# A change to a kernel

A Trainium2 kernel in raw Bass for eight cores. Each change is traced through the code before it is run; then its result is given, and at the end why.

## The inputs

From the reference program:

~~~python
kernel_name = 'mk_prb_d1_jaxref_1024_6d8bc7'
~~~

The reference program's inputs, by name, type and shape, before any split over the cores:

~~~text
L0_attn_x: float32 [8, 4096, 1024]
L0_attn_Wq: float32 [1024, 1024]
L0_attn_Wk: float32 [1024, 1024]
L0_attn_Wv: float32 [1024, 1024]
L0_attn_Wf: float32 [1024, 256]
L0_attn_g_norm_w: float32 [256]
L0_attn_Wo: float32 [1024, 1024]
L0_ffn_W_r: float32 [1024, 1024]
L0_ffn_W_k: float32 [1024, 1024]
L0_ffn_W_v: float32 [1024, 1024]
L0_ffn_mu_r: float32 [1024]
L0_ffn_mu_k: float32 [1024]
~~~

## The kernel

This version passes the check below. Parts that the changes do not touch are left out, as marked.

~~~python
import contextlib
import numpy as np
import ml_dtypes
import concourse.bass as bass
import concourse.mybir as mybir
from concourse.bass_utils import run_bass_kernel_spmd
F32 = mybir.dt.float32
BF16 = mybir.dt.bfloat16
AF = mybir.ActivationFunctionType
ALU = mybir.AluOpType
AX = mybir.AxisListType.X
# ... lines 12 to 20 stand in the diff
    "v_mixr", "v_mixk",
    "v_pt",
    "v_PtT",
    "v_bm",
    "v_G",
# ... lines 26 to 31 stand in the diff
    "v_hilo",
    "v_Sp",
# ... lines 34 to 42 left out
    "t_q", "t_k", "t_r", "t_v", "t_kf", "t_vf", "t_wo", "t_f", "t_d",
    "t_A", "t_ST", "t_lg", "t_hk", "t_hv", "t_PtT", "t_B", "t_o", "t_xT",
)
# ... lines 46 to 59 stand in the diff
class Waits:
    def __init__(self, engine):
        self.engine, self.seen = engine, {}
    def wait_ge(self, sem, value):
        if value > self.seen.get(sem, 0):
            self.seen[sem] = value
            self.engine.wait_ge(sem, value)
def build_program(T=4096):
    nc = bass.Bass("TRN2", target_bir_lowering=False, dynamic_dma_scratch_size=4096)
    NCH = T // 128
    NS = T // 256
    x_d = nc.dram_tensor("x", [T, 1024], F32, kind="ExternalInput").ap()
    w_d = {nm: nc.dram_tensor(nm, [1024, 1024], F32, kind="ExternalInput").ap()
           for nm in ("wq", "wk", "wv", "wo", "wrt", "wkt", "wvt")}
    w_d["wf"] = nc.dram_tensor("wf", [1024, 256], F32, kind="ExternalInput").ap()
    mur_d = nc.dram_tensor("mur", [128, 8], F32, kind="ExternalInput").ap()
    muk_d = nc.dram_tensor("muk", [128, 8], F32, kind="ExternalInput").ap()
    gnw_d = nc.dram_tensor("gnw", [256], F32, kind="ExternalInput").ap()
    identb_d = nc.dram_tensor("identb", [128, 128], BF16, kind="ExternalInput").ap()
    mask4_d = nc.dram_tensor("mask4", [128, 512], BF16, kind="ExternalInput").ap()
# ... lines 80 to 83 left out
    with es:
        def sb(name, shape, dt):
            return es.enter_context(nc.sbuf_tensor(name, shape, dt))
        def ps(name, shape, dt=F32):
            return es.enter_context(nc.psum_tensor(name, shape, dt))
        w_sb = {nm: sb(nm + "_sb", [128, 8192], BF16)
                for nm in ("wq", "wk", "wv", "wo", "wrt", "wkt", "wvt")}
        w_sb["wf"] = sb("wf_sb", [128, 2048], BF16)
        identb = sb("identb_sb", [128, 128], BF16)
        mask4 = sb("mask4_sb", [128, 512], BF16)
        utri = sb("utri_sb", [128, 128], BF16)
        mur = sb("mur_sb", [128, 8], F32)
        muk = sb("muk_sb", [128, 8], F32)
        gn = sb("gn_sb", [128, 256], F32)
        c_eps = sb("c_eps", [128, 1], F32)
        c_one = sb("c_one", [128, 1], F32)
        xnT = [sb("xnT0", [128, 8 * 272], BF16), sb("xnT1", [128, 8 * 272], BF16)]
# ... lines 101 to 108 stand in the diff
        xb = [sb("xb0", [128, 1024], F32), sb("xb1", [128, 1024], F32)]
        F_sb = [sb("F0", [128, 1024], F32), sb("F1", [128, 1024], F32)]
        t_r = sb("t_r", [128, 2048], F32)
        krelu = [sb("krelu0", [128, 512], BF16), sb("krelu1", [128, 512], BF16)]
# ... lines 113 to 122 left out
        kT = sb("kT", [128, 2048], BF16)
# ... lines 124 to 133 left out
        o_bf = [sb("o_bf0", [128, 1024], BF16), sb("o_bf1", [128, 1024], BF16)]
        oT = [sb("oT0", [128, 1024], BF16), sb("oT1", [128, 1024], BF16)]
# ... lines 136 to 139 left out
        rs = sb("rs", [128, 8], F32)
# ... lines 141 to 145 left out
        ssm = sb("ssm", [128, 8], F32)
        negmax = sb("negmax", [128, 2], F32)
        pD = [ps("pD0", [128, 512]), ps("pD1", [128, 512]), ps("pD2", [128, 512])]
        pA = ps("pA", [128, 512])
        pL = ps("pL", [128, 512])
        pO = [ps("pO0", [128, 512]), ps("pO1", [128, 512])]
        pT = ps("pT", [128, 1024], BF16)
        S = {n: es.enter_context(nc.semaphore(n)) for n in SEMS}
# ... lines 154 to 159 stand in the diff
        def _(e):
            w = Waits(e)
# ... lines 162 to 167 stand in the diff
                w.wait_ge(S["s_lam"], s + 1)
                e.dma_start(out=row_d[s % 2:s % 2 + 1, :], in_=lam[127:128, :]).then_inc(S["d_row"], 16)
# ... lines 170 to 174 left out
                e.dma_start(out=letc[:, (s % 2) * 4:(s % 2) * 4 + 4],
                            in_=row_d[s % 2, :].rearrange("(a p) -> p a", p=128),
                            allow_slow_non_contiguous=True).then_inc(S["d_letc"], 16)
            def store(c):
                w.wait_ge(S["v_wo"], 2 * c + 2)
                e.dma_start(out=out_d[c * 128:(c + 1) * 128, :], in_=F_sb[c % 2][:]).then_inc(
                    S["d_out%d" % (c % 2)], 16)
            def tokens_by_feature(c):
# ... lines 183 to 188 stand in the diff
            def out_by_feature(c):
# ... lines 190 to 222 stand in the diff
            store(2 * NS - 1)
            w.wait_ge(S["d_out0"], 16 * NS)
            w.wait_ge(S["d_out1"], 16 * NS)
        @blk.gpsimd
        def _(e):
            w = Waits(e)
            def load_w(nm):
                e.dma_start(out=w_sb[nm][:].rearrange("p (i c) -> p i c", i=8),
                            in_=w_d[nm].rearrange("(i p) c -> p i c", p=128)).then_inc(S["d_" + nm], 16)
# ... lines 232 to 240 stand in the diff
                                    op0=ALU.add, op1=ALU.mult).then_inc(S["g_xn"], 1)
            def square(s, g):
# ... lines 243 to 248 stand in the diff
                j = c % 2
# ... lines 250 to 272 stand in the diff
        def _(e):
            w = Waits(e)
            def free_bank(kind, i):
# ... lines 276 to 279 left out
            def by_feature(kind, s, g, wt, src):
# ... lines 281 to 287 left out
                m.then_inc(S["t_" + kind], 1)
            def by_token(kind, i, h2, wt, src, ready=None):
                free_bank(kind, i)
                bank = bank_of(kind, i)
                for d in range(8):
                    if ready is not None:
                        w.wait_ge(ready[0], ready[1] + d // 2 + 1)
                    m = e.matmul(out=bank[:], lhsT=src(d),
                                 rhs=wt[:, d * 1024 + h2 * 512:d * 1024 + h2 * 512 + 512],
# ... lines 297 to 306 stand in the diff
                by_feature("k", s, g, w_sb["wk"], lambda d: xnT3[s % 2][:, d, 16:272])
            def r(s, g):
                w.wait_ge(S["d_wrt"], 16)
# ... lines 310 to 316 stand in the diff
                by_token("v", 4 * s + g, g % 2, w_sb["wv"],
                         lambda d: xnT3[s % 2][:, d, 16 + j * 128:144 + j * 128])
# ... lines 319 to 325 stand in the diff
                by_token("vf", 4 * s + g, g % 2, w_sb["wvt"],
                         lambda d: kact[:, d * 256 + j * 128:d * 256 + j * 128 + 128],
                         ready=(S["g_kact"], 4 * s))
            def wo(c, h2):
                w.wait_ge(S["d_wo"], 16)
                w.wait_ge(S["d_oT%d" % (c % 2)], 16 * (c // 2 + 1))
                by_token("wo", 2 * c + h2, h2, w_sb["wo"],
                         lambda d: oT[c % 2][:, d * 128:(d + 1) * 128])
            def gates(s):
                w.wait_ge(S["d_wf"], 16)
# ... lines 336 to 342 left out
                m.then_inc(S["t_f"], 1)
            def decays(s):
                w.wait_ge(S["s_e"], s + 1)
                w.wait_ge(S["v_hilo"], s + 1)
                e.matmul(out=pL[:], lhsT=utri[:], rhs=l_hi[:], start=True, stop=False)
                e.matmul(out=pL[:], lhsT=utri[:], rhs=l_lo[:], start=False, stop=True).then_inc(S["t_d"], 1)
            def scores(c):
                s, j = c // 2, c % 2
                w.wait_ge(S["s_k"], 4 * s + 4)
# ... lines 352 to 354 left out
                    w.wait_ge(S["v_am"], c)
# ... lines 356 to 367 stand in the diff
                                    identity=identb[:])
                m.then_inc(S["t_ST"], 1)
            def logits(c):
# ... lines 371 to 378 left out
                for h in range(4):
                    lg = pL[:, j * 256 + h * 64:j * 256 + h * 64 + 64]
                    e.matmul(out=lg, lhsT=Am[j][:, h * 128:(h + 1) * 128],
# ... lines 382 to 394 stand in the diff
                for h in range(4):
                    for ii in (0, 1):
# ... lines 397 to 401 left out
                for h in range(4):
# ... lines 403 to 409 stand in the diff
                s, j = c // 2, c % 2
# ... lines 411 to 413 left out
                for n in (0, 1):
                    m = e.transpose(out=pT[:, n * 128:(n + 1) * 128], in_=Pt[j][:, n * 128:(n + 1) * 128],
                                    identity=identb[:])
                m.then_inc(S["t_PtT"], 1)
            def token_weights(c):
# ... lines 419 to 430 left out
            def read_out(c):
# ... lines 432 to 438 left out
                    w.wait_ge(S["v_Gv"], 2 * c + 2)
# ... lines 440 to 476 stand in the diff
                    r(s, g)
                gates(s)
# ... lines 479 to 481 left out
                v(s, 2)
# ... lines 483 to 496 stand in the diff
                kf(s, 3)
                weights_by_slot(c0)
# ... lines 499 to 507 left out
            last = NCH - 1
# ... lines 509 to 522 left out
        def _(e):
            w = Waits(e)
            step = [0]
            def seq(inst):
                step[0] += 1
                inst.then_inc(S["v_seq"], 1)
            def after():
                w.wait_ge(S["v_seq"], step[0])
            def norm_stats(s):
                w.wait_ge(S["g_xn"], 2 * s)
# ... lines 533 to 544 left out
            def weights(c):
                s, j = c // 2, c % 2
                w.wait_ge(S["s_sme"], c + 1)
                w.wait_ge(S["t_PtT"], c - 1)
                e.tensor_tensor(out=Pt[j][:], in0=sm_e[j], in1=lam[:, j * 256:(j + 1) * 256],
                                op=ALU.mult).then_inc(S["v_pt"], 1)
# ... lines 551 to 559 left out
            def mask_b(c):
                w.wait_ge(S["t_B"], c + 1)
                w.wait_ge(S["t_o"], 2 * c)
                e.scalar_tensor_tensor(out=Bm[:], in0=pA[:], scalar=-1.0, in1=mask4[:],
                                       op0=ALU.mult, op1=ALU.mult).then_inc(S["v_bm"], 1)
            def mask_a(c):
                j = c % 2
                w.wait_ge(S["t_A"], c + 1)
                w.wait_ge(S["t_lg"], c - 1)
                e.scalar_tensor_tensor(out=Am[j][:], in0=pA[:], scalar=-SCALE, in1=mask4[:],
                                       op0=ALU.mult, op1=ALU.mult).then_inc(S["v_am"], 1)
            def key_state(c):
                w.wait_ge(S["t_hk"], c + 1)
                w.wait_ge(S["v_Hbf"], c)
                e.tensor_tensor(out=G[:], in0=pO[0][:], in1=G[:], op=ALU.add).then_inc(S["v_G"], 1)
            def key_decay(c):
# ... lines 576 to 582 left out
                w.wait_ge(S["t_lg"], c + 1)
# ... lines 584 to 587 left out
            def value_state(c):
                s = c // 2
                w.wait_ge(S["t_hv"], c + 1)
                w.wait_ge(S["v_Hv"], 2 * c)
                w.wait_ge(S["d_letc"], 16 * ((c - 1) // 2 + 1))
# ... lines 593 to 597 left out
            def value_state_bf(c):
                s = c // 2
                w.wait_ge(S["t_o"], 2 * c + 2)
                w.wait_ge(S["d_letc"], 16 * (s + 1))
                w.wait_ge(S["v_Gv"], 2 * c + 2)
                for n in (0, 1):
                    half = slice(n * 256, (n + 1) * 256)
# ... lines 605 to 607 left out
            def weight_sums(c):
                j = c % 2
                w.wait_ge(S["s_sme"], c + 1)
# ... lines 611 to 627 stand in the diff
            def normalize_out(c):
                j = c % 2
                for h in range(4):
                    hs = slice(h * 256, (h + 1) * 256)
                    e.scalar_tensor_tensor(out=o_bf[j][:, hs], in0=o_bf[j][:, hs],
# ... lines 633 to 642 stand in the diff
                after()
            def mix_r(s, tiles):
                w.wait_ge(S["t_r"], 4 * s)
                for i in tiles:
                    b = i * 256
                    m = e.scalar_tensor_tensor(out=xr[:, b:b + 256], in0=xk[:, b:b + 256],
# ... lines 649 to 654 stand in the diff
                    b = i * 256
                    e.scalar_tensor_tensor(out=xk[:, b:b + 256], in0=xk[:, b:b + 256],
                                           scalar=muk[:, i:i + 1], in1=xnT3[s % 2][:, i, 15:271],
                                           op0=ALU.mult, op1=ALU.add).then_inc(S["v_mixk"], 1)
                w.wait_ge(S["v_mixk"], 9 * s + 8)
                e.tensor_copy(out=xnT3[1 - s % 2][:, :, 15], in_=xnT3[s % 2][:, :, 271]).then_inc(S["v_mixk"], 1)
            def split_log(s):
# ... lines 662 to 667 left out
            def slots(s):
                w.wait_ge(S["s_lam"], s + 1)
                w.wait_ge(S["s_gate"], s + 1)
                w.wait_ge(S["t_hv"], 2 * s)
                e.scalar_tensor_tensor(out=Sp[:], in0=t_e[:], scalar=1.0, in1=linv[:],
                                       op0=ALU.subtract, op1=ALU.mult).then_inc(S["v_Sp"], 1)
            def slots_by_slot(s):
                w.wait_ge(S["t_ST"], s + 1)
                w.wait_ge(S["t_B"], 2 * s)
                e.tensor_copy(out=ST[:], in_=pT[:, 0:512]).then_inc(S["v_ST"], 1)
            def logits(c):
                s, j = c // 2, c % 2
                w.wait_ge(S["t_lg"], c + 1)
# ... lines 681 to 683 left out
                e.tensor_tensor(out=sm_lg, in0=pL[:, j * 256:(j + 1) * 256],
                                in1=lam[:, j * 256:(j + 1) * 256], op=ALU.mult).then_inc(S["v_lg"], 1)
# ... lines 686 to 688 left out
            def gated_ffn(s, g):
                n = 4 * s + g
# ... lines 691 to 697 stand in the diff
                j = c % 2
                f = F_sb[j][:, h2 * 512:(h2 + 1) * 512]
                w.wait_ge(S["t_wo"], 2 * c + h2 + 1)
                w.wait_ge(S["d_F%d" % j], 16 * (c // 2 + 1))
                e.tensor_tensor(out=f, in0=bank_of("wo", 2 * c + h2)[:], in1=f, op=ALU.add
                                ).then_inc(S["v_wo"], 1)
            def halve_wvt():
                for h2 in (0, 1):
                    w.wait_ge(S["d_wvt%d" % h2], 16)
# ... lines 707 to 710 left out
            for t, val in ((c_eps, EPS), (c_one, 1.0), (letc, 0.0), (G, 0.0), (Gv, 0.0), (Hbf, 0.0),
                           (Hv, 0.0), (PtTz[0], 0.0), (PtTz[1], 0.0)):
                seq(e.memset(t[:], val))
            seq(e.memset(xnT3[0][:, :, 15], 0.0))
# ... lines 715 to 765 stand in the diff
                    key_decay(c0)
                    gated_ffn(s, 1)
                    logits(c1)
                    value_state_bf(c0)
# ... lines 770 to 776 stand in the diff
            logits(c1)
            gated_ffn(NS - 1, 0)
# ... lines 779 to 797 left out
        def _(e):
            w = Waits(e)
            step = [0]
            def seq(inst):
                step[0] += 1
                inst.then_inc(S["s_seq"], 1)
            def after():
                w.wait_ge(S["s_seq"], step[0])
            def norm_rstd(s):
                w.wait_ge(S["v_init"], 1)
                w.wait_ge(S["v_ln"], s + 1)
                w.wait_ge(S["g_xn"], 2 * s)
                seq(e.activation(out=lnr[:], in_=mv[:].rearrange("p (j n) -> p j n", j=2)[:, :, 1],
                                 func=AF.Ln, bias=c_eps[:, 0:1]))
                after()
# ... lines 813 to 848 stand in the diff
                w.wait_ge(S["s_l"], s + 1)
                e.activation(out=t_e[:], in_=t_l[:], func=AF.Exp, scale=-0.125).then_inc(S["s_gate"], 1)
            def decays(s):
                w.wait_ge(S["t_d"], s + 1)
                w.wait_ge(S["v_pt"], 2 * s)
                w.wait_ge(S["d_row"], 16 * s)
                seq(e.activation(out=lam[:], in_=pL[:], func=AF.Exp))
                e.activation(out=linv[:], in_=pL[:], func=AF.Exp, scale=-1.0).then_inc(S["s_lam"], 1)
            def softmax_exp(c):
                j = c % 2
                w.wait_ge(S["v_max"], c + 1)
                w.wait_ge(S["v_pt"], c - 1)
                e.activation(out=sm_e[j], in_=sm_lg, func=AF.Exp, bias=negmax[:, j:j + 1]
                             ).then_inc(S["s_sme"], 1)
# ... lines 863 to 868 stand in the diff
                           ).then_inc(S["s_ocp"], 1)
# ... lines 870 to 914 stand in the diff
                v(s, 2)
                decays(s)
# ... lines 917 to 926 left out
            last = NCH - 1
# ... lines 928 to 968 left out
~~~

## The check

Each version is built for the chip and then run in the instruction-level simulator with its race detector on. The run must end, and the outputs must be finite and agree with the reference within bounds. A version can fail by a data race, a semaphore race, a deadlock, NaN or inf, wrong values, a read of memory that it has not written, or a refusal by the build. The simulator fills memory that was never written with NaN and refuses most reads of bytes that still belong to an earlier tile.

## Change 1, to the kernel above

~~~diff
--- before.py
+++ after.py
@@ -12,9 +12,9 @@
 EPS = 1e-5
 SCALE = 0.0625
 SEMS = (
-    "d_const", "d_x0", "d_x1", "d_F0", "d_F1", "d_out0", "d_out1",
+    "d_id", "d_const", "d_x0", "d_x1", "d_F0", "d_F1", "d_out0", "d_out1",
     "d_row", "d_lbc", "d_letc", "d_kT", "d_xT0", "d_xT1", "d_oT0", "d_oT1",
-    "d_wq", "d_wk", "d_wrt", "d_wf", "d_wv", "d_wkt", "d_wvt0", "d_wvt1", "d_wo",
+    "d_wq0", "d_wq1", "d_wk", "d_wrt", "d_wf", "d_wv", "d_wkt", "d_wvt0", "d_wvt1", "d_wo",
     "v_seq",
     "v_init",
     "v_ln",
@@ -26,6 +26,7 @@
     "v_Hbf",
     "v_Gv",
     "v_Hv",
+    "v_rs",
     "v_v3",
     "v_osc",
     "v_am",
@@ -46,14 +47,23 @@
 EVAC = {"q": "s_q", "k": "s_k", "r": "s_r", "v": "s_v", "kf": "s_kf", "vf": "v_vf", "wo": "v_wo"}
 def dense_order(ns):
     order = []
-    for s in range(ns):
+    for kind in ("q", "k", "q", "k", "r"):
+        t = sum(1 for o in order if o[0] == kind)
+        order += [(kind, t + g) for g in range(4)]
+    order += [("r", 4 + g) for g in range(4)]
+    order += [("v", g) for g in range(7)]
+    order += [("kf", g) for g in range(4)]
+    order += [("v", 7)]
+    order += [("vf", g) for g in range(4)]
+    order += [("kf", 4 + g) for g in range(4)]
+    order += [("wo", g) for g in range(4)]
+    order += [("vf", 4 + g) for g in range(4)]
+    for s in range(2, ns):
+        p = 4 * (s - 1)
         for kind in ("q", "k", "r"):
             order += [(kind, 4 * s + g) for g in range(4)]
-        p = 4 * (s - 1)
         order += [("v", 4 * s), ("v", 4 * s + 1), ("v", 4 * s + 2), ("kf", 4 * s)]
-        order += [("wo", p), ("wo", p + 1)] if s else []
-        order += [("kf", 4 * s + 1)]
-        order += [("wo", p + 2), ("wo", p + 3)] if s else []
+        order += [("wo", p), ("wo", p + 1), ("kf", 4 * s + 1), ("wo", p + 2), ("wo", p + 3)]
         order += [("kf", 4 * s + 2), ("kf", 4 * s + 3), ("v", 4 * s + 3)]
         order += [("vf", 4 * s + g) for g in range(4)]
     return order + [("wo", 4 * (ns - 1) + g) for g in range(4)]
@@ -101,8 +111,8 @@
         xnT3 = [t[:].rearrange("p (i t) -> p i t", i=8) for t in xnT]
         xr = sb("xr", [128, 2048], BF16)
         xk = sb("xk", [128, 2048], BF16)
-        q_sb = sb("q_sb", [128, 2048], BF16)
-        k_sb = sb("k_sb", [128, 2048], BF16)
+        q_buf = sb("q_sb", [128, 2048], BF16)
+        k_buf = sb("k_sb", [128, 2048], BF16)
         v_sb = sb("v_sb", [128, 2048], BF16)
         kact = sb("kact", [128, 2048], BF16)
         xn_bf = sb("xn_bf", [128, 2048], BF16)
@@ -154,6 +164,21 @@
         blk = es.enter_context(nc.Block())
         ORDER = dense_order(NS)
         PLACE = {kg: n for n, kg in enumerate(ORDER)}
+        q_first = F_sb[1][:].bitcast(BF16)
+        def q_cols(s, a, n):
+            return q_buf[:, a:a + n] if s else q_first[:, a:a + n]
+        def k_cols(s, a, n):
+            return k_buf[:, a:a + n] if s else oT[a // 1024][:, a % 1024:a % 1024 + n]
+        def r_cols(s, g):
+            return t_r[:, g * 512:g * 512 + 512] if s else xb[g // 2][:, g % 2 * 512:g % 2 * 512 + 512]
+        def v_of(s):
+            return v_sb if s else xn_bf
+        def xr_of(s):
+            return kact if s == 1 else xr
+        def xk_of(s):
+            return xr if s == 1 else xk
+        def rms_before(s):
+            return s + (s > 0)
         def bank_of(kind, i):
             return pD[PLACE[kind, i] % 3]
         @blk.sync
@@ -162,6 +187,8 @@
             def load_x(s):
                 for j in (0, 1):
                     w.wait_ge(S["g_xn"], 2 * (s - 1) + j + 1)
+                    if s == 2:
+                        w.wait_ge(S["v_vf"], 2 * j + 2)
                     c = 2 * s + j
                     e.dma_start(out=xb[j][:], in_=x_d[c * 128:(c + 1) * 128, :]).then_inc(S["d_x%d" % j], 16)
             def last_gates(s):
@@ -183,6 +210,7 @@
                 s, j = c // 2, c % 2
                 w.wait_ge(S["g_xn"], c + 1)
                 w.wait_ge(S["t_v"], 4 * (s - 1))
+                w.wait_ge(S["t_f"], s - 1)
                 w.wait_ge(S["v_mixk"], 9 * (s - 1))
                 e.dma_start_transpose(out=xnT3[s % 2][:, :, 16 + j * 128:144 + j * 128],
                                       in_=xn_bf[:, j * 1024:(j + 1) * 1024]).then_inc(S["d_xT%d" % j], 16)
@@ -190,33 +218,35 @@
                 j = c % 2
                 w.wait_ge(S["v_osc"], 4 * c + 4)
                 w.wait_ge(S["t_wo"], 2 * (c - 1))
+                w.wait_ge(S["t_A"], 2)
+                w.wait_ge(S["t_xT"], 6)
                 e.dma_start_transpose(out=oT[j][:].rearrange("p (i t) -> p i t", i=8), in_=o_bf[j][:]
                                       ).then_inc(S["d_oT%d" % j], 16)
             load_x(0)
-            for csrc, cdst in [(identb_d, identb), (mur_d, mur), (muk_d, muk), (mask4_d, mask4),
+            e.dma_start(out=identb[:], in_=identb_d).then_inc(S["d_id"], 16)
+            for csrc, cdst in [(mur_d, mur), (muk_d, muk), (mask4_d, mask4),
                                (utri_d, utri), (gnw_d.partition_broadcast(128), gn)]:
                 e.dma_start(out=cdst[:], in_=csrc).then_inc(S["d_const"], 16)
-            w.wait_ge(S["d_wq"], 16)
             load_x(1)
             def keys_by_token(s):
                 w.wait_ge(S["s_k"], 4 * s + 4)
                 w.wait_ge(S["t_hk"], 2 * s)
-                e.dma_start_transpose(out=kT[:].rearrange("p (n f) -> p n f", n=16), in_=k_sb[:]
+                e.dma_start_transpose(out=kT[:].rearrange("p (n f) -> p n f", n=16), in_=k_buf[:]
                                       ).then_inc(S["d_kT"], 16)
-            for s in range(NS):
+            last_gates(0)
+            load_x(2)
+            for s in range(1, NS):
                 keys_by_token(s)
-                if s > 0:
-                    out_by_feature(2 * s - 2)
-                    out_by_feature(2 * s - 1)
-                if s + 1 < NS:
+                out_by_feature(2 * s - 2)
+                out_by_feature(2 * s - 1)
+                if s < NS - 1:
                     tokens_by_feature(2 * s + 2)
                     tokens_by_feature(2 * s + 3)
                 if s + 2 < NS:
                     load_x(s + 2)
                 last_gates(s)
-                if s > 0:
-                    store(2 * s - 2)
-                    store(2 * s - 1)
+                store(2 * s - 2)
+                store(2 * s - 1)
             out_by_feature(2 * NS - 2)
             out_by_feature(2 * NS - 1)
             store(2 * NS - 2)
@@ -232,9 +262,12 @@
             def normalize(s):
                 w.wait_ge(S["s_rstd"], s + 1)
                 for j in (0, 1):
-                    w.wait_ge(S["d_xT%d" % j], 16 * (s - 1))
+                    w.wait_ge(S["d_xT%d" % j], 16 * (s - 2))
                     if s == 1:
                         w.wait_ge(S["t_xT"], j + 1)
+                    if s == 2:
+                        w.wait_ge(S["t_o"], 4)
+                        w.wait_ge(S["t_hv"], 2)
                     w.wait_ge(S["d_x%d" % j], 16 * (s + 1))
                     e.tensor_scalar(out=xn_bf[:, j * 1024:(j + 1) * 1024], in0=xb[j][:],
                                     scalar1=negm[:, j:j + 1], scalar2=lnr[:, j:j + 1],
@@ -243,6 +276,7 @@
                 n = 4 * s + g
                 w.wait_ge(S["s_kf"], n + 1)
                 w.wait_ge(S["t_vf"], 4 * s)
+                w.wait_ge(S["t_r"], 8)
                 e.tensor_tensor(out=kact[:, g * 512:(g + 1) * 512], in0=krelu[n % 2][:],
                                 in1=krelu[n % 2][:], op=ALU.mult).then_inc(S["g_kact"], 1)
             def add_x(c):
@@ -250,23 +284,27 @@
                 w.wait_ge(S["v_vf"], 2 * c + 2)
                 e.dma_start(out=F_sb[j][:], in_=x_d[c * 128:(c + 1) * 128, :], accum_op=ALU.add
                             ).then_inc(S["d_F%d" % j], 16)
-            load_w("wq")
+            def load_half(nm, h2):
+                half = slice(h2 * 512, (h2 + 1) * 512)
+                e.dma_start(out=w_sb[nm][:].rearrange("p (i c) -> p i c", i=8)[:, :, half],
+                            in_=w_d[nm].rearrange("(i p) c -> p i c", p=128)[:, :, half]
+                            ).then_inc(S["d_%s%d" % (nm, h2)], 16)
+            load_half("wq", 0)
+            load_half("wq", 1)
             normalize(0)
-            for nm in ("wk", "wrt", "wf", "wv", "wkt"):
+            load_w("wk")
+            load_w("wrt")
+            normalize(1)
+            for nm in ("wf", "wv", "wkt"):
                 load_w(nm)
-            for h2 in (0, 1):
-                half = slice(h2 * 512, (h2 + 1) * 512)
-                e.dma_start(out=w_sb["wvt"][:].rearrange("p (i c) -> p i c", i=8)[:, :, half],
-                            in_=w_d["wvt"].rearrange("(i p) c -> p i c", p=128)[:, :, half]
-                            ).then_inc(S["d_wvt%d" % h2], 16)
+            load_half("wvt", 0)
+            load_half("wvt", 1)
+            load_w("wo")
             for s in range(NS):
-                if s + 1 < NS:
+                if 0 < s < NS - 1:
                     normalize(s + 1)
                 for g in range(4):
                     square(s, g)
-                if s == 0:
-                    w.wait_ge(S["d_letc"], 16)
-                    load_w("wo")
                 add_x(2 * s)
                 add_x(2 * s + 1)
         @blk.tensor
@@ -297,10 +335,10 @@
                                  start=(d == 0), stop=(d == 7))
                 m.then_inc(S["t_" + kind], 1)
             def q(s, g):
-                w.wait_ge(S["d_wq"], 16)
-                w.wait_ge(S["s_xT"], 2)
-                w.wait_ge(S["d_xT0"], 16 * s)
-                w.wait_ge(S["d_xT1"], 16 * s)
+                w.wait_ge(S["d_wq%d" % (g // 2)], 16)
+                w.wait_ge(S["s_xT"], min(2 * s + 2, 4))
+                w.wait_ge(S["d_xT0"], 16 * (s - 1))
+                w.wait_ge(S["d_xT1"], 16 * (s - 1))
                 by_feature("q", s, g, w_sb["wq"], lambda d: xnT3[s % 2][:, d, 16:272])
             def k(s, g):
                 w.wait_ge(S["d_wk"], 16)
@@ -310,7 +348,7 @@
                 w.wait_ge(S["v_mixr"], 8 * s + 8)
                 j = g // 2
                 by_token("r", 4 * s + g, g % 2, w_sb["wrt"],
-                         lambda d: xr[:, d * 256 + j * 128:d * 256 + j * 128 + 128])
+                         lambda d: xr_of(s)[:, d * 256 + j * 128:d * 256 + j * 128 + 128])
             def v(s, g):
                 w.wait_ge(S["d_wv"], 16)
                 j = g // 2
@@ -319,7 +357,7 @@
             def kf(s, g):
                 w.wait_ge(S["d_wkt"], 16)
                 w.wait_ge(S["v_mixk"], 9 * s + 8)
-                by_feature("kf", s, g, w_sb["wkt"], lambda d: xk[:, d * 256:(d + 1) * 256])
+                by_feature("kf", s, g, w_sb["wkt"], lambda d: xk_of(s)[:, d * 256:(d + 1) * 256])
             def vf(s, g):
                 w.wait_ge(S["v_wvt"], 2 * (g % 2) + 2)
                 j = g // 2
@@ -356,12 +394,12 @@
                 for h in range(4):
                     for ii in (0, 1):
                         o = (2 * h + ii) * 256 + j * 128
-                        m = e.matmul(out=pA[:, h * 128:(h + 1) * 128], lhsT=k_sb[:, o:o + 128],
-                                     rhs=q_sb[:, o:o + 128], start=(ii == 0), stop=(ii == 1))
+                        m = e.matmul(out=pA[:, h * 128:(h + 1) * 128], lhsT=k_cols(s, o, 128),
+                                     rhs=q_cols(s, o, 128), start=(ii == 0), stop=(ii == 1))
                 m.then_inc(S["t_A"], 1)
             def slots_by_slot(s):
                 w.wait_ge(S["v_PtT"], 4 * s)
-                w.wait_ge(S["s_xT"], 2)
+                w.wait_ge(S["s_xT"], 6)
                 w.wait_ge(S["v_Sp"], s + 1)
                 for n in range(4):
                     m = e.transpose(out=pT[:, n * 128:(n + 1) * 128], in_=Sp[:, n * 128:(n + 1) * 128],
@@ -382,13 +420,14 @@
                              rhs=Sp[:, j * 256 + h * 64:j * 256 + h * 64 + 64], start=True, stop=False)
                     for ii in (0, 1):
                         o = (2 * h + ii) * 256 + j * 128
-                        m = e.matmul(out=lg, lhsT=q_sb[:, o:o + 128],
+                        m = e.matmul(out=lg, lhsT=q_cols(s, o, 128),
                                      rhs=Hbf[:, (ii * 4 + h) * 64:(ii * 4 + h) * 64 + 64],
                                      start=False, stop=(ii == 1))
                 m.then_inc(S["t_lg"], 1)
             def updates(c):
                 s, j = c // 2, c % 2
-                w.wait_ge(S["d_kT"], 16 * (s + 1))
+                w.wait_ge(S["s_xT"], 6)
+                w.wait_ge(S["d_kT"], 16 * s)
                 w.wait_ge(S["v_Sp"], s + 1)
                 w.wait_ge(S["s_v"], 4 * s + 2 * j + 2)
                 w.wait_ge(S["s_ocp"], 2 * c)
@@ -403,7 +442,7 @@
                     p = (h % 2) * 64
                     m = e.matmul(out=pO[1][p:p + 64, (h // 2) * 256:(h // 2) * 256 + 256],
                                  lhsT=Sp[:, j * 256 + h * 64:j * 256 + h * 64 + 64],
-                                 rhs=v_sb[:, j * 1024 + h * 256:j * 1024 + h * 256 + 256],
+                                 rhs=v_of(s)[:, j * 1024 + h * 256:j * 1024 + h * 256 + 256],
                                  start=True, stop=True)
                 m.then_inc(S["t_hv"], 1)
             def weights_by_slot(c):
@@ -440,37 +479,109 @@
                 for h in range(4):
                     region = pO[h // 2][:, (h % 2) * 256:(h % 2) * 256 + 256]
                     e.matmul(out=region, lhsT=Bm[:, h * 128:(h + 1) * 128],
-                             rhs=v_sb[:, j * 1024 + h * 256:j * 1024 + h * 256 + 256],
+                             rhs=v_of(s)[:, j * 1024 + h * 256:j * 1024 + h * 256 + 256],
                              start=True, stop=False)
                     m = e.matmul(out=region, lhsT=PtTz[j][:, h * 128:(h + 1) * 128],
                                  rhs=Hv[:, (h // 2) * 256:(h // 2) * 256 + 256], start=False, stop=True)
                     if h % 2 == 1:
                         m.then_inc(S["t_o"], 1)
             def first_tokens(c):
-                w.wait_ge(S["d_const"], 16 * 6)
+                w.wait_ge(S["d_id"], 16)
                 w.wait_ge(S["g_xn"], c + 1)
                 w.wait_ge(S["s_xT"], c)
                 for i in range(8):
                     m = e.transpose(out=pT[:, i * 128:(i + 1) * 128],
-                                    in_=xn_bf[:, c * 1024 + i * 128:c * 1024 + i * 128 + 128],
+                                    in_=xn_bf[:, c % 2 * 1024 + i * 128:c % 2 * 1024 + i * 128 + 128],
                                     identity=identb[:])
+                m.then_inc(S["t_xT"], 1)
+            def first_keys(n):
+                w.wait_ge(S["s_k"], 2 * n + 2)
+                w.wait_ge(S["s_xT"], 4 + n)
+                for i in range(8):
+                    m = e.transpose(out=pT[:, i * 128:(i + 1) * 128],
+                                    in_=k_cols(0, n * 1024 + i * 128, 128), identity=identb[:])
                 m.then_inc(S["t_xT"], 1)
             first_tokens(0)
             first_tokens(1)
-            for s in range(NS):
-                c0, c1, old = 2 * s, 2 * s + 1, s > 0
+            for g in range(4):
+                q(0, g)
+            for g in range(4):
+                k(0, g)
+            first_tokens(2)
+            first_tokens(3)
+            q(1, 0)
+            first_keys(0)
+            q(1, 1)
+            first_keys(1)
+            q(1, 2)
+            q(1, 3)
+            for g in range(4):
+                k(1, g)
+            for s in (0, 1):
+                for g in range(4):
+                    r(s, g)
+            gates(0)
+            scores(0)
+            for g in range(4):
+                v(0, g)
+            decays(0)
+            scores(1)
+            for g in range(3):
+                v(1, g)
+            slots_by_slot(0)
+            kf(0, 0)
+            kf(0, 1)
+            logits(0)
+            updates(0)
+            kf(0, 2)
+            kf(0, 3)
+            weights_by_slot(0)
+            v(1, 3)
+            vf(0, 0)
+            token_weights(0)
+            vf(0, 1)
+            read_out(0)
+            logits(1)
+            vf(0, 2)
+            vf(0, 3)
+            updates(1)
+            weights_by_slot(1)
+            gates(1)
+            token_weights(1)
+            kf(1, 0)
+            read_out(1)
+            kf(1, 1)
+            scores(2)
+            kf(1, 2)
+            decays(1)
+            scores(3)
+            kf(1, 3)
+            slots_by_slot(1)
+            wo(0, 0)
+            wo(0, 1)
+            logits(2)
+            updates(2)
+            wo(1, 0)
+            wo(1, 1)
+            weights_by_slot(2)
+            vf(1, 0)
+            token_weights(2)
+            vf(1, 1)
+            read_out(2)
+            logits(3)
+            vf(1, 2)
+            vf(1, 3)
+            for s in range(2, NS):
+                c0, c1 = 2 * s, 2 * s + 1
                 q(s, 0)
-                if old:
-                    updates(c0 - 1)
-                    weights_by_slot(c0 - 1)
+                updates(c0 - 1)
+                weights_by_slot(c0 - 1)
                 q(s, 1)
                 q(s, 2)
-                if old:
-                    token_weights(c0 - 1)
+                token_weights(c0 - 1)
                 q(s, 3)
                 k(s, 0)
-                if old:
-                    read_out(c0 - 1)
+                read_out(c0 - 1)
                 for g in (1, 2, 3):
                     k(s, g)
                 for g in range(4):
@@ -483,14 +594,12 @@
                 decays(s)
                 scores(c1)
                 kf(s, 0)
-                if old:
-                    wo(c0 - 2, 0)
-                    wo(c0 - 2, 1)
+                wo(c0 - 2, 0)
+                wo(c0 - 2, 1)
                 slots_by_slot(s)
                 kf(s, 1)
-                if old:
-                    wo(c0 - 1, 0)
-                    wo(c0 - 1, 1)
+                wo(c0 - 1, 0)
+                wo(c0 - 1, 1)
                 logits(c0)
                 updates(c0)
                 kf(s, 2)
@@ -611,17 +720,17 @@
                 seq(e.reduce_sum(out=ssm[:, 4 * j:4 * j + 4],
                                  in_=sm_e[j].rearrange("p (h m) -> p h m", h=4), axis=AX))
                 after()
-                seq(e.reciprocal(out=rs[:, 4 * j:4 * j + 4], in_=ssm[:, 4 * j:4 * j + 4]))
+                e.reciprocal(out=rs[:, 4 * j:4 * j + 4], in_=ssm[:, 4 * j:4 * j + 4]).then_inc(S["v_rs"], 1)
             def mean_squares(s, cols=slice(0, 8)):
-                after()
+                w.wait_ge(S["v_rs"], 2 * s + cols.stop // 4)
                 seq(e.tensor_tensor(out=v2[:, cols], in0=rs[:, cols], in1=rs[:, cols], op=ALU.mult))
                 after()
                 w.wait_ge(S["s_ssq"], 8 * s + cols.stop)
-                w.wait_ge(S["s_rms"], s)
+                w.wait_ge(S["s_rms"], rms_before(s))
                 e.tensor_tensor(out=v3[:, cols], in0=ssq[:, cols], in1=v2[:, cols], op=ALU.mult
                                 ).then_inc(S["v_v3"], 1)
             def out_scale(s, cols=slice(0, 8)):
-                w.wait_ge(S["s_rms"], s + 1 + cols.start // 4)
+                w.wait_ge(S["s_rms"], rms_before(s) + 1 + cols.start // 4)
                 w.wait_ge(S["v_osc"], 8 * s)
                 seq(e.tensor_tensor(out=osc[:, cols], in0=rstd[:, cols], in1=rs[:, cols], op=ALU.mult))
                 after()
@@ -633,10 +742,11 @@
                                            scalar=osc[:, 4 * j + h:4 * j + h + 1], in1=gn[:],
                                            op0=ALU.mult, op1=ALU.mult).then_inc(S["v_osc"], 1)
             def mix_difference(s):
-                w.wait_ge(S["s_xT"], 2)
-                w.wait_ge(S["d_xT0"], 16 * s)
-                w.wait_ge(S["d_xT1"], 16 * s)
+                w.wait_ge(S["s_xT"], min(2 * s + 2, 4))
+                w.wait_ge(S["d_xT0"], 16 * (s - 1))
+                w.wait_ge(S["d_xT1"], 16 * (s - 1))
                 w.wait_ge(S["t_kf"], 4 * s)
+                w.wait_ge(S["s_ssq"], min(8 * s, 8))
                 seq(e.tensor_tensor(out=xk[:].rearrange("p (i t) -> p i t", i=8),
                                     in0=xnT3[s % 2][:, :, 16:272], in1=xnT3[s % 2][:, :, 15:271],
                                     op=ALU.subtract))
@@ -649,6 +759,27 @@
                                                scalar=mur[:, i:i + 1], in1=xnT3[s % 2][:, i, 15:271],
                                                op0=ALU.mult, op1=ALU.add)
                     m.then_inc(S["v_mixr"], 1)
+            def mix_second():
+                w.wait_ge(S["s_xT"], 4)
+                w.wait_ge(S["v_mixk"], 9)
+                for n in (0, 1):
+                    t = slice(4 * n, 4 * n + 4)
+                    seq(e.tensor_tensor(out=o_bf[n][:].rearrange("p (i t) -> p i t", i=4),
+                                        in0=xnT3[1][:, t, 16:272], in1=xnT3[1][:, t, 15:271],
+                                        op=ALU.subtract))
+                after()
+                for i in range(8):
+                    b = i % 4 * 256
+                    e.scalar_tensor_tensor(out=kact[:, i * 256:i * 256 + 256], in0=o_bf[i // 4][:, b:b + 256],
+                                           scalar=mur[:, i:i + 1], in1=xnT3[1][:, i, 15:271],
+                                           op0=ALU.mult, op1=ALU.add).then_inc(S["v_mixr"], 1)
+                w.wait_ge(S["t_r"], 4)
+                for i in range(8):
+                    b = i % 4 * 256
+                    e.scalar_tensor_tensor(out=xr[:, i * 256:i * 256 + 256], in0=o_bf[i // 4][:, b:b + 256],
+                                           scalar=muk[:, i:i + 1], in1=xnT3[1][:, i, 15:271],
+                                           op0=ALU.mult, op1=ALU.add).then_inc(S["v_mixk"], 1)
+                e.tensor_copy(out=xnT3[0][:, :, 15], in_=xnT3[1][:, :, 271]).then_inc(S["v_mixk"], 1)
             def mix_k(s):
                 w.wait_ge(S["v_mixr"], 8 * s + 8)
                 for i in range(8):
@@ -691,7 +822,7 @@
                 w.wait_ge(S["t_vf"], n + 1)
                 w.wait_ge(S["s_r"], n + 1)
                 w.wait_ge(S["d_out%d" % (g // 2)], 16 * s)
-                e.scalar_tensor_tensor(out=F_sb[g // 2][:, g % 2 * 512:g % 2 * 512 + 512], in0=t_r[:, g * 512:(g + 1) * 512], scalar=1.0,
+                e.scalar_tensor_tensor(out=F_sb[g // 2][:, g % 2 * 512:g % 2 * 512 + 512], in0=r_cols(s, g), scalar=1.0,
                                        in1=bank_of("vf", n)[:], op0=ALU.add, op1=ALU.mult
                                        ).then_inc(S["v_vf"], 1)
             def add_attention(c, h2):
@@ -715,51 +846,105 @@
             after()
             e.memset(krelu[0][:], 0.0).then_inc(S["v_init"], 1)
             norm_stats(0)
-            w.wait_ge(S["d_const"], 16 * 6)
-            for s in range(NS):
-                c0, c1, old = 2 * s, 2 * s + 1, s > 0
-                if old:
-                    weights(c0 - 1)
+            norm_stats(1)
+            w.wait_ge(S["d_const"], 16 * 5)
+            first, last = slice(0, 4), slice(4, 8)
+            mix_difference(0)
+            mix_r(0, range(8))
+            mix_k(0)
+            mix_second()
+            split_log(0)
+            mask_a(0)
+            mask_a(1)
+            slots(0)
+            slots_by_slot(0)
+            logits(0)
+            key_state(0)
+            weights(0)
+            value_state(0)
+            weights_by_slot(0)
+            halve_wvt()
+            gated_ffn(0, 0)
+            mask_b(0)
+            key_decay(0)
+            gated_ffn(0, 1)
+            logits(1)
+            value_state_bf(0)
+            gated_ffn(0, 2)
+            weights(1)
+            weight_sums(0)
+            weight_sums(1)
+            gated_ffn(0, 3)
+            weights_by_slot(1)
+            key_state(1)
+            value_state(1)
+            mean_squares(0, first)
+            mask_b(1)
+            out_scale(0, first)
+            normalize_out(0)
+            key_decay(1)
+            value_state_bf(1)
+            split_log(1)
+            mask_a(2)
+            mean_squares(0, last)
+            out_scale(0, last)
+            normalize_out(1)
+            mask_a(3)
+            norm_stats(2)
+            slots(1)
+            slots_by_slot(1)
+            add_attention(0, 0)
+            add_attention(0, 1)
+            logits(2)
+            key_state(2)
+            weights(2)
+            value_state(2)
+            add_attention(1, 0)
+            add_attention(1, 1)
+            weights_by_slot(2)
+            gated_ffn(1, 0)
+            mask_b(2)
+            key_decay(2)
+            gated_ffn(1, 1)
+            logits(3)
+            value_state_bf(2)
+            gated_ffn(1, 2)
+            gated_ffn(1, 3)
+            weight_sums(2)
+            for s in range(2, NS):
+                c0, c1 = 2 * s, 2 * s + 1
+                weights(c0 - 1)
                 mix_difference(s)
-                if old:
-                    weights_by_slot(c0 - 1)
-                    key_state(c0 - 1)
-                    value_state(c0 - 1)
-                    key_decay(c0 - 1)
+                weights_by_slot(c0 - 1)
+                key_state(c0 - 1)
+                value_state(c0 - 1)
+                key_decay(c0 - 1)
                 mix_r(s, range(0, 4))
-                if old:
-                    mask_b(c0 - 1)
+                mask_b(c0 - 1)
                 mix_r(s, range(4, 8))
-                if old:
-                    value_state_bf(c0 - 1)
-                    weight_sums(c0 - 1)
+                value_state_bf(c0 - 1)
+                weight_sums(c0 - 1)
                 mix_k(s)
-                if s + 1 < NS:
+                if s < NS - 1:
                     norm_stats(s + 1)
-                if old:
-                    mean_squares(s - 1)
-                    out_scale(s - 1)
-                    normalize_out(c0 - 2)
+                mean_squares(s - 1)
+                out_scale(s - 1)
+                normalize_out(c0 - 2)
                 split_log(s)
                 mask_a(c0)
-                if old:
-                    normalize_out(c0 - 1)
+                normalize_out(c0 - 1)
                 mask_a(c1)
                 slots(s)
-                if old:
-                    add_attention(c0 - 2, 0)
-                    add_attention(c0 - 2, 1)
+                add_attention(c0 - 2, 0)
+                add_attention(c0 - 2, 1)
                 slots_by_slot(s)
-                if old:
-                    add_attention(c0 - 1, 0)
-                    add_attention(c0 - 1, 1)
+                add_attention(c0 - 1, 0)
+                add_attention(c0 - 1, 1)
                 logits(c0)
                 key_state(c0)
                 weights(c0)
                 value_state(c0)
                 weights_by_slot(c0)
-                if s == 0:
-                    halve_wvt()
                 if s < NS - 1:
                     gated_ffn(s, 0)
                     mask_b(c0)
@@ -770,7 +955,6 @@
                     gated_ffn(s, 2)
                     gated_ffn(s, 3)
                     weight_sums(c0)
-            first, last = slice(0, 4), slice(4, 8)
             c0, c1 = NCH - 2, NCH - 1
             key_decay(c0)
             mask_b(c0)
@@ -813,36 +997,45 @@
                 e.activation(out=lnr[:], in_=lnr[:], func=AF.Exp, scale=-0.5).then_inc(S["s_rstd"], 1)
             def q(s, g):
                 w.wait_ge(S["t_q"], 4 * s + g + 1)
-                w.wait_ge(S["t_lg"], 2 * s)
-                e.activation(out=q_sb[:, g * 512:(g + 1) * 512], in_=bank_of("q", 4 * s + g)[:],
+                if s > 1:
+                    w.wait_ge(S["t_lg"], 2 * s)
+                e.activation(out=q_cols(s, g * 512, 512), in_=bank_of("q", 4 * s + g)[:],
                              func=AF.Silu).then_inc(S["s_q"], 1)
             def k(s, g):
                 w.wait_ge(S["t_k"], 4 * s + g + 1)
-                w.wait_ge(S["t_A"], 2 * s)
-                w.wait_ge(S["d_kT"], 16 * s)
-                e.activation(out=k_sb[:, g * 512:(g + 1) * 512], in_=bank_of("k", 4 * s + g)[:],
+                if s > 1:
+                    w.wait_ge(S["t_A"], 2 * s)
+                    w.wait_ge(S["d_kT"], 16 * (s - 1))
+                e.activation(out=k_cols(s, g * 512, 512), in_=bank_of("k", 4 * s + g)[:],
                              func=AF.Silu).then_inc(S["s_k"], 1)
             def r(s, g):
                 w.wait_ge(S["t_r"], 4 * s + g + 1)
-                w.wait_ge(S["v_vf"], 4 * s)
-                e.activation(out=t_r[:, g * 512:(g + 1) * 512], in_=bank_of("r", 4 * s + g)[:],
+                if s == 0:
+                    w.wait_ge(S["g_xn"], 4)
+                if s > 1:
+                    w.wait_ge(S["v_vf"], 4 * s)
+                e.activation(out=r_cols(s, g), in_=bank_of("r", 4 * s + g)[:],
                              func=AF.Tanh, scale=0.5).then_inc(S["s_r"], 1)
             def v(s, g):
                 w.wait_ge(S["t_v"], 4 * s + g + 1)
-                w.wait_ge(S["t_o"], 4 * s)
-                e.copy(out=v_sb[:, g * 512:(g + 1) * 512], in_=bank_of("v", 4 * s + g)[:]
+                w.wait_ge(S["t_xT"], 4)
+                if s > 1:
+                    w.wait_ge(S["t_o"], 4 * s)
+                e.copy(out=v_of(s)[:, g * 512:(g + 1) * 512], in_=bank_of("v", 4 * s + g)[:]
                        ).then_inc(S["s_v"], 1)
             def kf(s, g):
                 n = 4 * s + g
                 w.wait_ge(S["t_kf"], n + 1)
                 w.wait_ge(S["g_kact"], n - 1)
-                w.wait_ge(S["s_ssq"], 8 * s)
+                if s > 1:
+                    w.wait_ge(S["s_ssq"], 8 * s)
                 e.activation(out=krelu[n % 2][:], in_=bank_of("kf", n)[:], func=AF.Relu
                              ).then_inc(S["s_kf"], 1)
             def gate_log(s):
                 w.wait_ge(S["t_f"], s + 1)
                 w.wait_ge(S["v_Sp"], s)
                 w.wait_ge(S["v_hilo"], s)
+                w.wait_ge(S["v_rs"], 2 * s)
                 e.activation(out=t_e[:], in_=pL[:], func=AF.Exp, scale=-1.0).then_inc(S["s_e"], 1)
                 w.wait_ge(S["s_e"], s + 1)
                 e.activation(out=t_l[:], in_=t_e[:], func=AF.Ln, bias=c_one[:, 0:1]).then_inc(S["s_l"], 1)
@@ -863,6 +1056,7 @@
             def read_out(c):
                 j = c % 2
                 w.wait_ge(S["d_oT%d" % j], 16 * (c // 2))
+                w.wait_ge(S["v_mixk"], 18)
                 for half in (0, 1):
                     w.wait_ge(S["t_o"], 2 * c + half + 1)
                     e.copy(out=o_bf[j][:, half * 512:(half + 1) * 512], in_=pO[half][:]
@@ -870,45 +1064,98 @@
             def squares(c):
                 s, j = c // 2, c % 2
                 w.wait_ge(S["s_ocp"], 2 * c + 2)
-                w.wait_ge(S["v_v3"], s)
-                w.wait_ge(S["g_kact"], 4 * s + 4)
+                w.wait_ge(S["v_v3"], rms_before(s))
+                if s == 0:
+                    w.wait_ge(S["t_kf"], 4)
+                else:
+                    w.wait_ge(S["g_kact"], 4 * s + 4)
                 w.wait_ge(S["s_ssq"], 4 * c)
                 for h in range(4):
                     hs = slice(h * 256, (h + 1) * 256)
-                    e.activation(out=krelu[h // 2][:, h % 2 * 256:h % 2 * 256 + 256], in_=o_bf[j][:, hs], func=AF.Square,
+                    scratch = krelu[h // 2][:, h % 2 * 256:h % 2 * 256 + 256] if s else xk[:, hs]
+                    e.activation(out=scratch, in_=o_bf[j][:, hs], func=AF.Square,
                                  accum_out=ssq[:, 4 * j + h:4 * j + h + 1]).then_inc(S["s_ssq"], 1)
             def out_rstd(s, cols=slice(0, 8)):
-                w.wait_ge(S["v_v3"], s + 1 + cols.start // 4)
+                w.wait_ge(S["v_v3"], rms_before(s) + 1 + cols.start // 4)
                 w.wait_ge(S["v_osc"], 8 * s)
                 seq(e.activation(out=rstd[:, cols], in_=v3[:, cols], func=AF.Ln, scale=1.0 / 256.0,
                                  bias=c_eps[:, 0:1]))
                 after()
                 e.activation(out=rstd[:, cols], in_=rstd[:, cols], func=AF.Exp, scale=-0.5
                              ).then_inc(S["s_rms"], 1)
+            def first_keys(n):
+                w.wait_ge(S["t_xT"], 5 + n)
+                e.copy(out=kT[:, n * 1024:(n + 1) * 1024], in_=pT[:]).then_inc(S["s_xT"], 1)
+            def first_tokens(s):
+                for c in (2 * s, 2 * s + 1):
+                    w.wait_ge(S["t_xT"], c + 1)
+                    w.wait_ge(S["v_init"], 1)
+                    e.copy(out=xnT3[s][:, :, 16 + c % 2 * 128:144 + c % 2 * 128],
+                           in_=pT[:].rearrange("p (i t) -> p i t", i=8)).then_inc(S["s_xT"], 1)
             norm_rstd(0)
-            for c in (0, 1):
-                w.wait_ge(S["t_xT"], c + 1)
-                w.wait_ge(S["v_init"], 1)
-                e.copy(out=xnT3[0][:, :, 16 + c * 128:144 + c * 128],
-                       in_=pT[:].rearrange("p (i t) -> p i t", i=8)).then_inc(S["s_xT"], 1)
-            for s in range(NS):
-                c0, c1, old = 2 * s, 2 * s + 1, s > 0
+            first_tokens(0)
+            for g in range(4):
+                q(0, g)
+            norm_rstd(1)
+            for g in range(4):
+                k(0, g)
+            first_tokens(1)
+            q(1, 0)
+            first_keys(0)
+            q(1, 1)
+            first_keys(1)
+            q(1, 2)
+            q(1, 3)
+            for g in range(4):
+                k(1, g)
+            for s in (0, 1):
+                for g in range(4):
+                    r(s, g)
+            gate_log(0)
+            for g in range(4):
+                v(0, g)
+            decays(0)
+            for g in range(3):
+                v(1, g)
+            kf(0, 0)
+            kf(0, 1)
+            softmax_exp(0)
+            kf(0, 2)
+            kf(0, 3)
+            v(1, 3)
+            read_out(0)
+            softmax_exp(1)
+            squares(0)
+            gate_log(1)
+            out_rstd(0, slice(0, 4))
+            kf(1, 0)
+            read_out(1)
+            kf(1, 1)
+            squares(1)
+            kf(1, 2)
+            decays(1)
+            out_rstd(0, slice(4, 8))
+            kf(1, 3)
+            norm_rstd(2)
+            softmax_exp(2)
+            read_out(2)
+            softmax_exp(3)
+            squares(2)
+            for s in range(2, NS):
+                c0, c1 = 2 * s, 2 * s + 1
                 for g in range(4):
                     q(s, g)
                 k(s, 0)
-                if old:
-                    read_out(c0 - 1)
+                read_out(c0 - 1)
                 k(s, 1)
                 k(s, 2)
-                if old:
-                    squares(c0 - 1)
+                squares(c0 - 1)
                 k(s, 3)
                 for g in range(4):
                     r(s, g)
-                if old:
-                    out_rstd(s - 1)
+                out_rstd(s - 1)
                 gate_log(s)
-                if s + 1 < NS:
+                if s < NS - 1:
                     norm_rstd(s + 1)
                 v(s, 0)
                 v(s, 1)
~~~

### Trace

1. Inventory, in diff order.
- SEMS: adds `d_id`, `d_wq0/1`, `v_rs`.
- `dense_order`: new bank order for segments 0 and 1.
- Buffers for s=0: q in `F_sb[1]` (bitcast), k in `oT`, r in `xb`, v in `xn_bf`. For s=1: the r-mix in `kact`, the k-mix in `xr`.
- sync: `load_x`, `tokens_by_feature` and `out_by_feature` gain waits; `load_x(2)` is hoisted; the loop starts at s=1.
- gpsimd: `normalize(0)` and `normalize(1)` move among the weight loads; `normalize(s + 1)` runs for `0 < s < NS - 1`; `square` waits `t_r` 8; `wo` loads early.
- tensor: helper operands; `first_keys`; segments 0 and 1 written out by hand.
- vector: `v_rs`, `rms_before`, `mix_second`; segments 0 and 1 written out.
- scalar: per-segment waits, `squares` scratch in `xk`; segments 0 and 1 written out.

2. Does the bank order match the tensor program? ORDER starts q0-3, k0-3, q4-7, k4-7, r0-3, r4-7, v0-6, kf0-3, v7, vf0-3, kf4-7, wo0-3, vf4-7. The tensor code issues q(0), k(0), q(1), k(1), r(0), r(1), v(0,0..3), v(1,0..2), kf(0,*), v(1,3), vf(0,*), kf(1,*), wo(0/1,*), vf(1,*). The lists agree, so `PLACE % 3` follows issue order. The body of `free_bank` is left out.

3. q in `F_sb[1]`: could `gated_ffn(0, 2)` overwrite it while `scores` or `logits` still read? Vector runs `logits(1)` first, which waits `t_lg` c+1 = 2, after both logits matmul groups and, by program order of matmuls, after both scores. Closed.

4. k in `oT`: `out_by_feature` waits `t_A` 2 and `t_xT` 6. `t_xT` counts four token transposes and two key transposes, so 6 covers the key transposes, and `t_A` 2 covers the reads by `scores(0)` and `scores(1)`. The pT handoff runs `s_xT` 0, 1, 2, 3, then `first_keys` at 4 and 5, then `slots_by_slot` at 6. Each transpose follows the preceding copy. `updates` waits `s_xT` 6 before reading kT. Closed.

5. r in `xb`: scalar waits `g_xn` 4, after both normalizations have read xb. `load_x(2)` waits `v_vf` 2j+2, after `gated_ffn(0, 2j)` and `gated_ffn(0, 2j+1)` have read half j. v in `xn_bf`: the copy waits `t_xT` 4, and `normalize(2)` waits `t_o` 4 and `t_hv` 2. Memory use is ordered in both.

6. Second mix: `mix_second` puts differences in `o_bf`, and `read_out` waits `v_mixk` 18. It writes `kact`, and `square` waits `t_r` 8. It writes `xr` after `t_r` 4; kf(1) waits `v_mixk` 9*1+8 = 17, the eight muk products. `squares(0)` and `squares(1)` use `xk` after `t_kf` 4, and `mix_difference(2)` waits `t_kf` 8 and `s_ssq` 8. Column 15 of `xnT3[1]` comes from `mix_k(0)`, ahead of `v_mixk` 9. No unordered pair is found here.

7. RMS counts: `mean_squares(0, first)` waits `v_rs` 1 and the last half waits 2; `out_rstd(0, ...)` waits `v_v3` 1 then 2; `out_scale` waits `s_rms` 1 then 2. At s=1, `rms_before(1)` is 2, which fits two increments for segment 0. `d_const` counts five DMAs after identb moved to `d_id`, and the wait is 16*5. Closed.

8. Startup: do gpsimd and scalar make progress? `normalize(0)` waits `s_rstd` 1 from `norm_rstd(0)`, scalar's first item. `normalize(1)` waits 2; scalar runs `norm_rstd(1)` after q(0,*), which needs `normalize(0)` and `wq`, issued earlier. Then come the remaining weight loads. Segment 0 squares need `s_kf` 1..4. kf(0,2), n=2, waits `g_kact` 1 and kf(0,3) waits 2; gpsimd is already in `square(0, g)` at s=0, since `0 < s` skips normalize there. Segment 0 proceeds.

9. Segment 1 on gpsimd. After `square(0, 3)`, `add_x(0)` and `add_x(1)`, the trip s=1 satisfies `0 < s < NS - 1` (NS = 16 for the default T), so it begins with `normalize(2)`:
`w.wait_ge(S["s_rstd"], s + 1)`, that is `s_rstd` >= 3. Only afterwards come `square(1, 0..3)`. `g_kact` stands at 4 until then, since `square` is its printed incrementer, once per call.

10. Segment 1 on scalar, in program order: `kf(1, 0)`, `read_out(1)`, `kf(1, 1)`, `squares(1)`, `kf(1, 2)`, `decays(1)`, `out_rstd(0, slice(4, 8))`, `kf(1, 3)`, `norm_rstd(2)`. The wait in `kf` is `w.wait_ge(S["g_kact"], n - 1)` with n = 4s+g.
- kf(1,0): n=4, needs 3; met.
- kf(1,1): n=5, needs 4; met once segment 0's squares finish.
- kf(1,2): n=6, needs 5; needs `square(1, 0)`.
The third `s_rstd` increment comes from `norm_rstd(2)`, the third call, later on this same stream.

11. Is the cycle closed? Scalar at kf(1,2) waits for `g_kact` 5. That increment belongs to `square(1, 0)`, behind `normalize(2)` on gpsimd. `normalize(2)` waits for `s_rstd` 3, which belongs to `norm_rstd(2)`, behind kf(1,2) on scalar. A wait holds its own instruction stream, and the Trainium skill gives each engine its own stream and makes scalar and gpsimd queues strict FIFO, so neither later instruction can overtake. Could another increment help? `s_rstd` has only `norm_rstd(0)` and `norm_rstd(1)` before, giving 2. `s_rstd` and `g_kact` do not reset in the printed lines. The guard `if s > 1` in `kf` drops only the `s_ssq` wait, not this one.

12. Cross-check against the steady state. For s >= 2, scalar calls `norm_rstd(s + 1)` right after `gate_log(s)`, ahead of `v(s, 0)` and the kf group, so gpsimd's normalize passes before its squares are needed. The written-out segment 1 puts `norm_rstd(2)` after kf(1,3) while gpsimd keeps normalize first. The passing order therefore does not contain this cycle.

13. Does anything stop the run sooner? The added bitcasts and column slices are ordinary SBUF operands: `F_sb[1]` of 1024 fp32 holds 2048 bf16 values, and each `oT` half holds 1024. `xb` halves hold 512 fp32 each. No new large tensor is allocated. The reuse in steps 3 to 6 is ordered, and the earlier `squares(0)` scratch is guarded by `t_kf`. Left-out bodies such as `gates` and `scores` are not judged.

14. Weighing: the reuse of buffers holds in the printed lines, while the scalar/gpsimd cycle at segment 1 depends on no timing. The forecast is a hang: scalar stuck at kf(1,2) on `g_kact` >= 5, gpsimd stuck at `normalize(2)` on `s_rstd` >= 3, with the other engines running dry behind them.

Verdict before the run: it deadlocks (chance of passing: 3 in 100).

### Result

The version deadlocked.

~~~text
DeadlockException: Deadlock detected!
simulate(): machine quiescent with 5 timeline(s) still parked — deadlock:
  Core 0: ACT waits for PL, PL waits for ACT.
  Core 0: ACT is stuck at I-11438 (EventSemaphore, just before kernel.py:1032): g_kact (Sem167) is 4 and must be >= 5. PL I-565 (TensorTensor, kernel.py:280) would add 1, but comes 9 instructions after I-556, where PL is stuck; 59 more instructions would add to it.
  Core 0: PL is stuck at I-556 (EventSemaphore, just after kernel.py:285): s_rstd (Sem151) is 2 and must be >= 3. ACT I-11455 (Activation, kernel.py:997) would add 1, but comes 17 instructions after I-11438, where ACT is stuck; 13 more instructions would add to it.
  Core 0: SP is stuck at I-76 (EventSemaphore, just before kernel.py:223): v_osc (Sem140) is 4 and must be >= 8. DVE I-8999 (TensorScalarPtr, kernel.py:741) would add 1, but comes 3 instructions after I-8996, where DVE is stuck; 123 more instructions would add to it.
  Core 0: DVE is stuck at I-8996 (EventSemaphore, just before kernel.py:735): s_rms (Sem159) is 1 and must be >= 2. ACT I-11448 (Activation, kernel.py:1084) would add 1, but comes 10 instructions after I-11438, where ACT is stuck; 16 more instructions would add to it.
  Core 0: PE is stuck at I-1681 (EventSemaphore, just before kernel.py:405): v_Sp (Sem143) is 1 and must be >= 2. DVE I-9020 (TensorScalarPtr, kernel.py:803) would add 1, but comes 24 instructions after I-8996, where DVE is stuck; 14 more instructions would add to it.
~~~

## Trying a fix

Step 11 found this cycle: ACT at I-11438 has `g_kact` 4 of 5, PL at I-556 has `s_rstd` 2 of 3. SP, DVE and PE wait behind ACT. For segment 1, `square` must precede `normalize(2)`; moving `norm_rstd(2)` alone meets the late `norm_stats(2)`.

~~~diff
--- before.py
+++ after.py
@@ -302,8 +302,10 @@
             load_w("wo")
             for s in range(NS):
-                if 0 < s < NS - 1:
+                if 1 < s < NS - 1:
                     normalize(s + 1)
                 for g in range(4):
                     square(s, g)
+                if s == 1:
+                    normalize(2)
                 add_x(2 * s)
                 add_x(2 * s + 1)
~~~

`square(1, 0)` and `square(1, 1)` now supply `g_kact` 5 and 6, so scalar passes `kf(1, 3)` and reaches `norm_rstd(2)`. `normalize(2)` then feeds `tokens_by_feature(4)` and the stores behind it; none of the four squares needs those. Counts and space stay the same. The main risk is a race or a wait in a left-out body of the rewritten start, which the hang hid. Chance of passing: 72 in 100.

The patched version passed the check.

The run confirms that the patch cures the deadlock in the simulator; the patched version was not run on a chip. It gives up `normalize(2)` ahead of segment 1's squares. The cause's "`square` must precede `normalize(2)`" is too strong: `kf(1, 3)` needs only the first two squares, and calling both `norm_stats(2)` and `norm_rstd(2)` early enough is another possible order, which was not tried.

## Why change 1 failed

A wait holds everything later on its own stream; the code and the message show this, and the Trainium skill's architecture page gives each engine its own instruction stream, synchronised only through semaphores. Before the change, scalar ran `norm_rstd(s + 1)` straight after `gate_log(s)`, ahead of the kf group, so gpsimd could keep `normalize(s + 1)` in front of its squares. A chip would hang too (not run).

The trace in hindsight. The forecast was right, and by the true cause: steps 9 to 11 decided it. One side remark is false: step 1 has `normalize(0)` move among the weight loads, but it already stood between the `wq` and `wk` loads; only `normalize(1)` moved there. Step 2 set aside `free_bank`, and step 13 `gates` and `scores`, as left out; the patched version bears out the buffer reuse in steps 3 to 6 in the simulator only.

To carry over. When a software-pipelined loop is peeled by hand, recheck each wait between two engine streams in the new order: here, with `norm_rstd(2)` moved behind the kf group on scalar, `normalize(2)` on gpsimd had to come behind at least `square(1, 1)`, for which `kf(1, 3)` waits; the repair put it behind all four squares.
